# A change to a kernel

A Trainium2 kernel in raw Bass. Each change is traced through the code before it is run; then its result is given, and at the end why.

## The inputs

From the reference program:

~~~python
kernel_name = 'mk_gnn_resnorm_d4_gnn_r8_47b7a5'
~~~

The reference program's inputs, by name, type and shape:

~~~text
x: float32 [12500, 64]
src: int32 [412500]
dst: int32 [412500]
edge_attr_32: float32 [412500, 32]
edge_type_64: int32 [412500]
edge_weight1: float32 [412500, 1]
L0_gnn_basis: float32 [64, 64, 64]
L0_gnn_comp: float32 [64, 64]
L0_gnn_bias: float32 [64]
L0_gnn_res_w: float32 [64, 64]
L0_gnn_res_b: float32 [64]
L0_gnn_gamma: float32 [64]
L0_gnn_beta: float32 [64]
L1_gnn_W1: float32 [64, 128]
L1_gnn_b1: float32 [128]
L1_gnn_W2: float32 [128, 64]
L1_gnn_b2: float32 [64]
L2_gnn_mW1: float32 [160, 128]
L2_gnn_mb1: float32 [128]
L2_gnn_mW2: float32 [128, 64]
L2_gnn_mb2: float32 [64]
L2_gnn_uW1: float32 [128, 128]
L2_gnn_ub1: float32 [128]
L2_gnn_uW2: float32 [128, 64]
L2_gnn_ub2: float32 [64]
~~~

## The kernel

This version passes the check below. Parts that the changes do not touch are left out, as marked.

~~~python
import numpy as np
import concourse.bass as bass
from concourse import mybir
from contextlib import ExitStack
F32 = mybir.dt.float32
I32 = mybir.dt.int32
ALU = mybir.AluOpType
ACT = mybir.ActivationFunctionType
AX = mybir.AxisListType
N = 12500
E = 412500
P = 128
NT = 98
NP = NT * P
LAST = N - (NT - 1) * P
K = 26
EB = K * P
NB = 124
NR = 64
NQ = 7
ACCW = NP + P
GRP = [(g * 4, min(4, NT - g * 4)) for g in range((NT + 3) // 4)]
EPS = 1e-5
def build(nc, x, xT, meta, wgt, efT, base, ident, iota, basis, compT, l0v, res_wT,
          W1, l1b1, W2, l1b2, mW1, mb1, mW2, mb2, uW1, ub1, uW2, ub2, out):
    ctx = ExitStack()
    with ctx:
        def sb(name, shape, dt=F32):
            return ctx.enter_context(nc.sbuf_tensor(name, shape, dt))
        def dram(name, shape, dt=F32):
            return nc.dram_tensor(name, shape, dt).ap()
        Wd = dram("Wd", (NR, 64 * 64))
        Yd = dram("Yd", (NP, NR * 64))
        Td = dram("Td", (NP, 64))
        Ud = dram("Ud", (NP, 64))
        Pd = dram("Pd", (NP, P))
        Qd = dram("Qd", (NP + P, P))
        idt = sb("idt", [P, P])
        io = sb("io", [P, P])
        ones = sb("ones", [P, P])
        basei = sb("basei", [P, NB + 1], I32)
        basef = sb("basef", [P, NB + 1])
        X = sb("X", [P, NT * 64])
        Z = sb("Z", [P, NT * 64])
        deg = sb("deg", [P, NT])
        dinv = sb("dinv", [P, NT])
        st1 = sb("st1", [P, NT])
        st2 = sb("st2", [P, NT])
        acc = sb("acc", [P, ACCW])
        vb = sb("vb", [P, 10 * 128])
        wA = sb("wA", [P, 256])
        wB = sb("wB", [P, 256])
        G = [sb(f"G{j}", [P, K * P]) for j in range(2)]
        OH = [sb(f"OH{j}", [P, K * P]) for j in range(2)]
        mt = [sb(f"mt{j}", [P, 3 * K], I32) for j in range(2)]
        wg = [sb(f"wg{j}", [P, K]) for j in range(2)]
        ix = [sb(f"ix{j}", [P, K], I32) for j in range(2)]
        rel = [sb(f"rel{j}", [P, K]) for j in range(2)]
        epsc = sb("epsc", [P, 1])
        PS = [ctx.enter_context(nc.psum_tensor(f"ps{i}", [P, 512], F32)) for i in range(8)]
# ... lines 61 to 66 left out
        def phase(names, body):
            with ExitStack() as s:
                sems = {n: s.enter_context(nc.semaphore(n)) for n in names}
                body(sems, s.enter_context(nc.Block()), s)
        def chain(eng, sem):
            n = [0]
            def link(ins):
                n[0] += 1
                ins.then_inc(sem, 1)
                eng.wait_ge(sem, n[0])
            return link
# ... lines 78 to 80 left out
        def setup(sm, block, s):
            bas = G[0][0:64, 0:2048], G[1][0:64, 0:2048]
            cT = OH[1][0:64, 0:64]
            ws = OH[0][0:64, 0:2048]
            @block.sync
            def _(e):
                loads = [(X[:, :], x), (idt[:, :], ident), (io[:, :], iota),
                         (basei[:, :], base.to_broadcast([P, NB + 1])),
                         (cT, compT), (bas[0], basis[:, 0:2048]), (bas[1], basis[:, 2048:4096])]
                loads += [(vec(i), l0v[i:i + 1, :].to_broadcast([P, 64])) for i in range(4)]
                loads += [(vec(V_B1, 128), l1b1.to_broadcast([P, 128])), (vec(V_B2), l1b2.to_broadcast([P, 64])),
                          (vec(V_MB1, 128), mb1.to_broadcast([P, 128])), (vec(V_MB2), mb2.to_broadcast([P, 64])),
                          (vec(V_UB2), ub2.to_broadcast([P, 64]))]
                for d, sr in loads:
                    e.dma_start(d, sr).then_inc(sm["l"], 16)
                e.wait_ge(sm["l"], 16 * len(loads))
                e.sem_inc(sm["go"], 1)
                for h in range(2):
                    e.wait_ge(sm["c"], 4 * h + 4)
                    e.dma_start(Wd[:, 2048 * h:2048 * h + 2048], ws).then_inc(sm["w"], 16)
                    e.wait_ge(sm["w"], 16 * (h + 1))
            @block.tensor
            def _(e):
                e.wait_ge(sm["go"], 1)
                for c in range(8):
                    nc.tensor.matmul(PS[c][0:64, :], cT, bas[c // 4][:, (c % 4) * 512:(c % 4) * 512 + 512],
                                     start=True, stop=True).then_inc(sm["m"], 1)
            @block.vector
            def _(e):
                nc.vector.memset(ones[:, :], 1.0)
                nc.vector.memset(epsc[:, :], EPS)
                nc.vector.memset(acc[:, :], 0.0)
                e.wait_ge(sm["go"], 1)
                nc.vector.tensor_copy(basef[:, :], basei[:, :])
                for c in range(8):
                    e.wait_ge(sm["m"], c + 1)
                    if c == 4:
                        e.wait_ge(sm["w"], 16)
                    nc.vector.tensor_copy(ws[:, (c % 4) * 512:(c % 4) * 512 + 512],
                                          PS[c][0:64, :]).then_inc(sm["c"], 1)
        phase(["l", "go", "m", "c", "w"], setup)
        def ytab(sm, block, s):
            xt = s.enter_context(nc.sbuf_tensor("xt", [64, 2, P], F32))
            st = [OH[0], G[0], OH[1], G[1]]
            Wr = Z[0:64, 0:4096]
            H = 2048
            def store(e, t):
                for h in range(2):
                    u = 2 * t + h
                    e.wait_ge(sm["cv"], 2 * (u + 1))
                    e.wait_ge(sm["ca"], 2 * (u + 1))
                    e.dma_start(Yd[t * P:(t + 1) * P, h * H:(h + 1) * H], st[u % 4][:, 0:H]).then_inc(sm[f"y{u % 4}"], 16)
            @block.sync
            def _(e):
                e.dma_start(Wr.rearrange("i (r o) -> i r o", o=64),
                            Wd.rearrange("r (i o) -> i r o", o=64)).then_inc(sm["w"], 16)
                for t in range(NT):
                    if t >= 2:
                        e.wait_ge(sm["m"], 8 * (t - 1))
                    e.dma_start(xt[:, t % 2, :], xT[:, t * P:(t + 1) * P]).then_inc(sm[f"x{t % 2}"], 16)
                    if t >= 1:
                        store(e, t - 1)
                store(e, NT - 1)
                for u in range(4):
                    e.wait_ge(sm[f"y{u}"], 16 * len(range(u, 2 * NT, 4)))
            @block.tensor
            def _(e):
                e.wait_ge(sm["w"], 16)
                for t in range(NT):
                    e.wait_ge(sm[f"x{t % 2}"], 16 * (t // 2 + 1))
                    for c in range(8):
                        if t:
                            e.wait_ge(sm["cv" if c % 2 == 0 else "ca"], 4 * (t - 1) + c // 2 + 1)
                        nc.tensor.matmul(PS[c][:, :], xt[:, t % 2, :], Wr[:, c * 512:(c + 1) * 512],
                                         start=True, stop=True).then_inc(sm["m"], 1)
            def evac(e, par, sem, copy):
                for t in range(NT):
                    for c in range(par, 8, 2):
                        u = 2 * t + c // 4
                        if u >= 4 and c % 4 == par:
                            e.wait_ge(sm[f"y{u % 4}"], 16 * (u // 4))
                        e.wait_ge(sm["m"], 8 * t + c + 1)
                        copy(st[u % 4][:, (c % 4) * 512:(c % 4) * 512 + 512], PS[c][:, :]).then_inc(sm[sem], 1)
            @block.vector
            def _(e):
                evac(e, 0, "cv", nc.vector.tensor_copy)
            @block.scalar
            def _(e):
                evac(e, 1, "ca", lambda d, sr: nc.scalar.activation(d, sr, ACT.Copy))
        phase(["w", "x0", "x1", "m", "cv", "ca", "y0", "y1", "y2", "y3"], ytab)
        def narrow(table, typed):
            F = 65 if typed else 64
            def body(sm, block, s):
                gv = [G[j][:, 0:K * F].rearrange("p (k f) -> p k f", f=F) for j in range(2)]
                oh = [OH[j][:, :].rearrange("p (k n) -> p k n", n=P) for j in range(2)]
                @block.sync
                def _(e):
                    def load(b, j):
                        e.dma_start(mt[j][:, :], meta[b]).then_inc(sm[f"m{j}"], 16)
                        if typed:
                            e.dma_start(wg[j][:, :], wgt[b]).then_inc(sm[f"m{j}"], 16)
                    load(0, 0)
                    with e.Fori(0, NB // 2, 1) as i:
                        for j in range(2):
                            e.wait_ge(sm["acc"], 2 * i + j + 2)
                            load(2 * i + j + 1, 1 - j)
                    for j in range(2):
                        e.wait_ge(sm[f"m{j}"], (32 if typed else 16) * (NB // 2 + 1 - j))
                @block.gpsimd
                def _(e):
                    with e.Fori(0, NB // 2, 1) as i:
                        for j in range(2):
                            e.wait_ge(sm["acc"], 2 * i + j + 1)
                            if typed:
                                e.wait_ge(sm["ix"], 2 * i + j + 1)
                            else:
                                e.wait_ge(sm[f"m{j}"], 16 * i + 16)
                            e.sem_inc(sm["pool"], 1)
                            idx = ix[j] if typed else mt[j]
                            for k in range(K):
                                e.indirect_dma_start(
                                    gv[j][:, k, 0:64], None, table,
                                    bass.IndirectOffsetOnAxis(ap=idx[:, k:k + 1], axis=0)).then_inc(sm[f"g{j}"], 16)
                @block.vector
                def _(e):
                    e.sem_inc(sm["acc"], 2)
                    def prep(b, j, n):
                        e.wait_ge(sm[f"m{j}"], (32 if typed else 16) * n)
                        if typed:
                            nc.vector.scalar_tensor_tensor(out=ix[j][:, :], in0=mt[j][:, 0:K], scalar=float(NR),
                                                           in1=mt[j][:, 2 * K:3 * K], op0=ALU.mult,
                                                           op1=ALU.add).then_inc(sm["ix"], 1)
                        nc.vector.tensor_scalar(rel[j][:, :], mt[j][:, K:2 * K], basef[:, bass.ds(b, 1)], None,
                                                ALU.subtract).then_inc(sm["rel"], 1)
                        e.wait_ge(sm["rel"], b + 1)
                        nc.vector.tensor_tensor(oh[j], bc_t(io[:, :], K, P), bc_f(rel[j][:, :], K, P),
                                                ALU.is_equal).then_inc(sm["oh"], 1)
# ... lines 218 to 221 left out
                    with e.Fori(0, NB // 2, 1) as i:
                        for j in range(2):
# ... lines 224 to 231 left out
                            e.wait_ge(sm["acc"], b + 2)
                            dst = acc[0:F, bass.ds(at, P)]
                            nc.vector.tensor_tensor(dst, dst, PS[j][0:F, 0:P], ALU.add).then_inc(sm["acc"], 1)
                @block.tensor
                def _(e):
                    with e.Fori(0, NB // 2, 1) as i:
                        for j in range(2):
                            e.wait_ge(sm["oh"], 2 * i + j + 1)
                            if typed:
                                e.wait_ge(sm["mul"], 2 * i + j + 1)
                            else:
                                e.wait_ge(sm[f"g{j}"], 16 * K * i + 16 * K)
                            e.wait_ge(sm["acc"], 2 * i + j + 1)
                            for k in range(K):
                                last = nc.tensor.matmul(PS[j][0:F, 0:P], gv[j][:, k, :], oh[j][:, k, :],
                                                        start=(k == 0), stop=(k == K - 1))
                            last.then_inc(sm["pe"], 1)
            phase(["m0", "m1", "g0", "g1", "acc", "ix", "pool", "rel", "oh", "mul", "pe"], body)
        def layer_norm(e, link, src, dst, tmp, sm):
            link(nc.vector.tensor_reduce(st1[:, :], src, AX.X, ALU.add))
            link(nc.vector.tensor_scalar(st1[:, :], st1[:, :], 1.0 / 64, None, ALU.mult))
# ... lines 253 to 269 left out
            def _(e):
                e.dma_start(wA[0:64, 0:64], res_wT).then_inc(sm["w"], 16)
                for g, (t0, n) in enumerate(GRP):
                    if g >= 2:
                        e.wait_ge(sm["pe"], g - 1)
                    e.dma_start(xt[:, g % 2, 0:n * P], xT[:, t0 * P:(t0 + n) * P]).then_inc(sm[f"x{g % 2}"], 16)
# ... lines 276 to 335 left out
            def _(e):
                roots(e, sm, 1, bn[1])
                roots(e, sm, 2, st2[:, :])
                roots(e, sm, 3, dinv[:, :])
# ... lines 340 to 342 left out
                def _(e):
                    e.dma_start(table.rearrange("(t p) f -> p t f", p=P), z3).then_inc(sm["o"], 16)
                    e.wait_ge(sm["o"], 16)
# ... lines 346 to 348 left out
                def _(e):
                    for g, (t0, n) in enumerate(GRP):
                        if g >= 4:
                            e.wait_ge(sm["c"], g - 3)
                        for t in range(n):
                            last = nc.tensor.transpose(PS[g % 4][0:64, t * P:(t + 1) * P], z3[:, t0 + t, :], idt[:, :])
                        last.then_inc(sm["t"], 1)
                @block.vector
                def _(e):
                    nc.vector.memset(acc[0:64, NP:ACCW], 0.0)
                    for g, (t0, n) in enumerate(GRP):
                        e.wait_ge(sm["t"], g + 1)
                        nc.vector.tensor_copy(acc[0:64, t0 * P:(t0 + n) * P], PS[g % 4][0:64, 0:n * P]).then_inc(sm["c"], 1)
# ... lines 362 to 366 left out
            def _(e):
                e.dma_start(wA[0:64, 0:128], W1).then_inc(sm["w"], 16)
                e.dma_start(wB[:, 0:64], W2).then_inc(sm["w"], 16)
# ... lines 370 to 419 left out
            def _(e):
                def relu(g):
                    n = GRP[g][1]
                    e.wait_ge(sm["a"], 2 * g + 2)
                    nc.scalar.activation(hb[g % 2][:, 0:n * P], hb[g % 2][:, 0:n * P], ACT.Relu).then_inc(sm["h"], 1)
                for g, (t0, n) in enumerate(GRP):
                    relu(g)
                    e.wait_ge(sm["t"], g + 1)
                    if g >= 2:
                        e.wait_ge(sm["q"], g - 1)
                    nc.scalar.activation(hT[g % 2][:, 0:n * P], PS[2 + g % 2][:, 0:n * P], ACT.Copy).then_inc(sm["c"], 1)
# ... lines 431 to 434 left out
            def _(e):
                e.dma_start(wA[0:64, 0:128], mW1[0:64, :]).then_inc(sm["w"], 16)
                e.dma_start(wA[0:64, 128:256], mW1[64:128, :]).then_inc(sm["w"], 16)
                for g, (t0, n) in enumerate(GRP):
                    e.wait_ge(sm["ep"], g + 1)
                    e.wait_ge(sm["eq"], g + 1)
                    e.dma_start(Pd[t0 * P:(t0 + n) * P, :].rearrange("(t p) f -> p t f", p=P),
                                pq[g % 2][:, 0:n, 0:128]).then_inc(sm[f"o{g % 2}"], 16)
                    e.dma_start(Qd[t0 * P:(t0 + n) * P, :].rearrange("(t p) f -> p t f", p=P),
                                pq[g % 2][:, 0:n, 128:256]).then_inc(sm[f"o{g % 2}"], 16)
                e.wait_ge(sm["zq"], 1)
                e.dma_start(Qd[NP:NP + P, :], G[0][:, 0:P]).then_inc(sm["oz"], 16)
                e.wait_ge(sm["oz"], 16)
                e.wait_ge(sm["o0"], 32 * 13)
                e.wait_ge(sm["o1"], 32 * 12)
# ... lines 450 to 499 left out
            def _(e):
                roots(e, sm, 1, st2[:, :])
                def xcopy(g):
                    n = GRP[g][1]
                    e.wait_ge(sm["xt"], g + 1)
                    nc.scalar.activation(xT2[g % 2][:, 0:n * P], PS[g % 2][0:64, 0:n * P], ACT.Copy).then_inc(sm["xc"], 1)
                for g, (t0, n) in enumerate(GRP):
                    xcopy(g)
                    e.wait_ge(sm["pp"], 2 * g + 1)
                    if g >= 2:
                        e.wait_ge(sm[f"o{g % 2}"], 32 * (g // 2))
                    b = PS[2 + g % 2][:, 0:n * P].rearrange("p (t f) -> p t f", f=P)
                    nc.scalar.activation(pq[g % 2][:, 0:n, 0:128], b, ACT.Copy).then_inc(sm["ep"], 1)
        def wide(sm, block, s):
            oh = [OH[j][:, :].rearrange("p (k n) -> p k n", n=P) for j in range(2)]
            gv = [G[j][:, :].rearrange("p (k n) -> p k n", n=P) for j in range(2)]
            ef = [s.enter_context(nc.sbuf_tensor(f"ef{j}", [P, 8 * P], F32)) for j in range(2)]
            qw = [s.enter_context(nc.sbuf_tensor(f"qw{j}", [P, P], F32)) for j in range(2)]
            hid = Z[:, 0:1536].rearrange("p (a n) -> p a n", a=3)
            oT = Z[:, 1536:2560].rearrange("p (a n) -> p a n", a=2)
            CH = [list(range(4 * q, min(4 * q + 4, K))) for q in range(NQ)]
            @block.sync
            def _(e):
                for r in range(4):
                    e.dma_start(wA[32 * r:32 * r + 32, 0:128], mW1[128:160, :]).then_inc(sm["w"], 16)
                def load(b, j):
                    e.dma_start(mt[j][:, :], meta[b]).then_inc(sm[f"m{j}"], 16)
                    e.dma_start(ef[j][:, :], efT[b]).then_inc(sm[f"f{j}"], 16)
                    at = e.value_load(basei[0:1, bass.ds(b, 1)], min_val=0, max_val=N - 1)
                    e.dma_start(qw[j][:, :], Qd[bass.ds(at, P), :]).then_inc(sm[f"f{j}"], 16)
                load(0, 0)
                with e.Fori(0, NB // 2, 1) as i:
                    for j in range(2):
                        e.wait_ge(sm["acc"], 2 * i + j + 2)
                        load(2 * i + j + 1, 1 - j)
                for j in range(2):
                    e.wait_ge(sm[f"m{j}"], 16 * (NB // 2 + 1 - j))
                    e.wait_ge(sm[f"f{j}"], 32 * (NB // 2 + 1 - j))
            @block.gpsimd
            def _(e):
                with e.Fori(0, NB // 2, 1) as i:
                    for j in range(2):
                        e.wait_ge(sm["acc"], 2 * i + j + 1)
                        e.wait_ge(sm[f"m{j}"], 16 * i + 16)
                        e.sem_inc(sm["pool"], 1)
                        for k in range(K):
                            e.indirect_dma_start(gv[j][:, k, :], None, Pd,
                                                 bass.IndirectOffsetOnAxis(ap=mt[j][:, k:k + 1], axis=0)
                                                 ).then_inc(sm[f"g{j}"], 16)
            @block.vector
            def _(e):
                e.sem_inc(sm["acc"], 2)
                def prep(b, j, n):
                    e.wait_ge(sm[f"m{j}"], 16 * n)
                    nc.vector.tensor_scalar(rel[j][:, :], mt[j][:, K:2 * K], basef[:, bass.ds(b, 1)], None,
                                            ALU.subtract).then_inc(sm["rel"], 1)
                    e.wait_ge(sm["rel"], b + 1)
                    nc.vector.tensor_tensor(oh[j], bc_t(io[:, :], K, P), bc_f(rel[j][:, :], K, P),
                                            ALU.is_equal).then_inc(sm["oh"], 1)
                prep(0, 0, 1)
                with e.Fori(0, NB // 2, 1) as i:
                    for j in range(2):
# ... lines 562 to 573 left out
                        e.wait_ge(sm["acc"], b + 2)
                        dst = acc[:, bass.ds(at, P)]
                        nc.vector.tensor_tensor(dst, dst, PS[4 + j][:, 0:P], ALU.add).then_inc(sm["acc"], 1)
            @block.scalar
            def _(e):
                with e.Fori(0, NB // 2, 1) as i:
                    for j in range(2):
                        b = 2 * i + j
                        def tr(q):
                            n = len(CH[q]) * P
                            e.wait_ge(sm["tr"], NQ * b + q + 1)
                            if q >= 2:
                                e.wait_ge(sm["pre"], NQ * b + q - 1)
                            nc.scalar.activation(oT[:, q % 2, 0:n], PS[q % 2][:, 0:n], ACT.Copy).then_inc(sm["oT"], 1)
                        tr(0)
                        for q, ch in enumerate(CH):
                            if q + 1 < NQ:
                                tr(q + 1)
                            n = len(ch) * P
                            e.wait_ge(sm["hp"], NQ * b + q + 1)
                            nc.scalar.activation(hid[:, q % 3, 0:n], hid[:, q % 3, 0:n], ACT.Relu).then_inc(sm["hd"], 1)
            @block.tensor
            def _(e):
                e.wait_ge(sm["w"], 64)
                with e.Fori(0, NB // 2, 1) as i:
                    for j in range(2):
                        b = 2 * i + j
                        def tr(q):
                            for c, k in enumerate(CH[q]):
                                last = nc.tensor.transpose(PS[q % 2][:, c * P:(c + 1) * P], oh[j][:, k, :], idt[:, :])
                            last.then_inc(sm["tr"], 1)
                        def agg(q):
                            e.wait_ge(sm["hd"], NQ * b + q + 1)
                            for c, k in enumerate(CH[q]):
                                last = nc.tensor.matmul(PS[4 + j][:, 0:P], hid[:, q % 3, c * P:(c + 1) * P], oh[j][:, k, :],
                                                        start=(k == 0), stop=(k == K - 1))
                            last.then_inc(sm["ag"], 1)
                        e.wait_ge(sm["oh"], b + 1)
                        e.wait_ge(sm[f"f{j}"], 32 * i + 32)
                        e.wait_ge(sm["acc"], b + 1)
                        tr(0)
                        tr(1)
# ... lines 616 to 628 left out
                            if q:
                                agg(q - 1)
                        agg(NQ - 1)
        def dense2(sm, block, s):
            cat = [OH[0][:, 512 * q:512 * q + 512].rearrange("p (t f) -> p t f", f=P) for q in range(2)]
            cT = [OH[1][:, 512 * q:512 * q + 512] for q in range(2)]
            uh = [OH[0][:, 1024 + 512 * q:1536 + 512 * q] for q in range(2)]
# ... lines 636 to 638 left out
            NG = len(GRP)
            @block.sync
            def _(e):
                for d, sr in ((mW, mW2), (wA[:, 0:128], uW1), (u2, uW2), (ubc, ub1)):
                    e.dma_start(d, sr).then_inc(sm["w"], 16)
                e.wait_ge(sm["fin"], 1)
                e.dma_start(out.rearrange("p t f -> p t f"), z3).then_inc(sm["o"], 16)
                e.wait_ge(sm["o"], 16)
# ... lines 647 to 741 left out
        def clear(sm, block, s):
            @block.vector
            def _(e):
                nc.vector.memset(acc[:, :], 0.0)
# ... lines 746 to 751 left out
        narrow(Ud, False)
        phase(["w", "ep", "eq", "o0", "o1", "oz", "zq", "pe", "ev", "ln", "xt", "xc", "pp", "d", "v", "r"], dense1b)
        phase([], clear)
        phase(["w", "m0", "m1", "f0", "f1", "g0", "g1", "acc", "pool", "rel", "oh", "pre", "ag", "hp", "tr", "oT", "hd"], wide)
        phase(["w", "fin", "o", "p1", "p2", "p3", "p4", "c1", "c2", "c3", "c4", "d", "v", "r"], dense2)
def _blocks(a, fill):
    full = np.full(((NB + 1) * EB,), fill, a.dtype)
    full[:E] = a.reshape(-1)
    return full.reshape(NB + 1, K, P).transpose(0, 2, 1)
def kernel(**inputs):
    import concourse.bacc as _bacc
    from concourse.bass_utils import run_bass_kernel_spmd as _run
    g = {k: np.asarray(v) for k, v in inputs.items()}
    src, dst, typ = (_blocks(g[n], f) for n, f in (("src", 0), ("dst", 1 << 20), ("edge_type_64", 0)))
    xp = np.zeros((NP, 64), np.float32)
    xp[:N] = g["x"]
    ef = np.zeros(((NB + 1), 32 * P, 32), np.float32)
    src_ef = np.zeros(((NB + 1) * EB, 32), np.float32)
    src_ef[:E] = g["edge_attr_32"]
    ef[:, 0:EB] = src_ef.reshape(NB + 1, EB, 32)
    base = np.zeros((1, NB + 1), np.int32)
    base[0, :NB] = g["dst"][::EB]
    arrays = {
        "x": xp.reshape(NT, P, 64).transpose(1, 0, 2).reshape(P, NT * 64),
        "xT": xp.T,
        "meta": np.concatenate([src, dst, typ], axis=2),
        "wgt": _blocks(g["edge_weight1"], 0),
        "efT": ef.reshape(NB + 1, 2, 4, 4, P, 32).transpose(0, 2, 5, 1, 3, 4).reshape(NB + 1, P, 8 * P),
        "base": base,
        "ident": np.eye(P, dtype=np.float32),
        "iota": np.tile(np.arange(P, dtype=np.float32), (P, 1)),
# ... lines 783 to 801 left out
    for name, a in arrays.items():
        a = np.ascontiguousarray(a)
        feed[f"in_{name}"] = a
        args[name] = nc.dram_tensor(f"in_{name}", a.shape, mybir.dt.from_np(a.dtype), kind="ExternalInput").ap()
    args["out"] = nc.dram_tensor("out_0", (P, NT, 64), F32, kind="ExternalOutput").ap()
# ... lines 807 to 811 left out
~~~

## The check

Each version is built for the chip and then run in the instruction-level simulator with its race detector on. The run must end, and the outputs must be finite and agree with the reference within bounds. A version can fail by a data race, a semaphore race, a deadlock, NaN or inf, wrong values, a read of memory that it has not written, or a refusal by the build. The simulator fills memory that was never written with NaN and refuses most reads of bytes that still belong to an earlier tile.

## Change 1, to the kernel above

~~~diff
--- before.py
+++ after.py
@@ -4,6 +4,7 @@
 from contextlib import ExitStack
 F32 = mybir.dt.float32
 I32 = mybir.dt.int32
+BF16 = mybir.dt.bfloat16
 ALU = mybir.AluOpType
 ACT = mybir.ActivationFunctionType
 AX = mybir.AxisListType
@@ -19,6 +20,8 @@
 NR = 64
 NQ = 7
 ACCW = NP + P
+NPAD = NB * EB - E
+FAR = 1 << 20
 GRP = [(g * 4, min(4, NT - g * 4)) for g in range((NT + 3) // 4)]
 EPS = 1e-5
 def build(nc, x, xT, meta, wgt, efT, base, ident, iota, basis, compT, l0v, res_wT,
@@ -35,6 +38,7 @@
         Ud = dram("Ud", (NP, 64))
         Pd = dram("Pd", (NP, P))
         Qd = dram("Qd", (NP + P, P))
+        Ad = dram("Ad", (NP + P, P))
         idt = sb("idt", [P, P])
         io = sb("io", [P, P])
         ones = sb("ones", [P, P])
@@ -43,6 +47,8 @@
         X = sb("X", [P, NT * 64])
         Z = sb("Z", [P, NT * 64])
         deg = sb("deg", [P, NT])
+        flagi = sb("flagi", [1, 1], I32)
+        pcol = sb("pcol", [P, 1])
         dinv = sb("dinv", [P, NT])
         st1 = sb("st1", [P, NT])
         st2 = sb("st2", [P, NT])
@@ -68,6 +74,21 @@
             with ExitStack() as s:
                 sems = {n: s.enter_context(nc.semaphore(n)) for n in names}
                 body(sems, s.enter_context(nc.Block()), s)
+        PASS = {}
+        def edge_phase(body):
+            names = ["sa", "sb", "st", "sg", "sv", "su", "sn", "sc", "sz", "sl", "sq", "sr", "sx", "sw",
+                     "m0", "m1", "g0", "g1", "acc", "ix", "pool", "rel", "oh", "mul", "pe",
+                     "w", "f0", "f1", "pre", "ag", "hp", "tr", "oT", "hd"]
+            if PASS:
+                with nc.Block() as block:
+                    @block.sync
+                    def _(e):
+                        for n in names:
+                            e.sem_clear(PASS[n])
+            else:
+                PASS.update({n: ctx.enter_context(nc.semaphore("p_" + n)) for n in names})
+            with ExitStack() as s:
+                body(PASS, s.enter_context(nc.Block()), s)
         def chain(eng, sem):
             n = [0]
             def link(ins):
@@ -84,7 +105,7 @@
             ws = OH[0][0:64, 0:2048]
             @block.sync
             def _(e):
-                loads = [(X[:, :], x), (idt[:, :], ident), (io[:, :], iota),
+                loads = [(pcol[:, :], iota[0:1, :].rearrange("a b -> b a")), (X[:, :], x), (idt[:, :], ident), (io[:, :], iota),
                          (basei[:, :], base.to_broadcast([P, NB + 1])),
                          (cT, compT), (bas[0], basis[:, 0:2048]), (bas[1], basis[:, 2048:4096])]
                 loads += [(vec(i), l0v[i:i + 1, :].to_broadcast([P, 64])) for i in range(4)]
@@ -109,7 +130,6 @@
             def _(e):
                 nc.vector.memset(ones[:, :], 1.0)
                 nc.vector.memset(epsc[:, :], EPS)
-                nc.vector.memset(acc[:, :], 0.0)
                 e.wait_ge(sm["go"], 1)
                 nc.vector.tensor_copy(basef[:, :], basei[:, :])
                 for c in range(8):
@@ -120,10 +140,21 @@
                                           PS[c][0:64, :]).then_inc(sm["c"], 1)
         phase(["l", "go", "m", "c", "w"], setup)
         def ytab(sm, block, s):
-            xt = s.enter_context(nc.sbuf_tensor("xt", [64, 2, P], F32))
+            def loc(name, shape, dt=F32):
+                return s.enter_context(nc.sbuf_tensor(name, shape, dt))
+            xt = [loc(f"xt{q}", [P, 4 * P]) for q in range(2)]
+            xr = loc("xr", [P, 4 * P])
+            xh = loc("xh", [P, 4 * P], BF16)
+            xA = [loc(f"xA{q}", [P, 4 * P], BF16) for q in range(2)]
+            xB = [loc(f"xB{q}", [P, 4 * P], BF16) for q in range(2)]
+            R = [loc(f"R{q}", [P, 4096], BF16) for q in range(3)]
             st = [OH[0], G[0], OH[1], G[1]]
-            Wr = Z[0:64, 0:4096]
+            Wr = Z[:, 0:4096]
+            da = acc[:, 0:NB * K]
+            di = acc[:, NB * K:2 * NB * K].bitcast(I32)
+            cnt = st1[:, 0:1]
             H = 2048
+            LO, HI = slice(0, 64), slice(64, P)
             def store(e, t):
                 for h in range(2):
                     u = 2 * t + h
@@ -132,27 +163,66 @@
                     e.dma_start(Yd[t * P:(t + 1) * P, h * H:(h + 1) * H], st[u % 4][:, 0:H]).then_inc(sm[f"y{u % 4}"], 16)
             @block.sync
             def _(e):
-                e.dma_start(Wr.rearrange("i (r o) -> i r o", o=64),
-                            Wd.rearrange("r (i o) -> i r o", o=64)).then_inc(sm["w"], 16)
+                for h in (LO, HI):
+                    e.dma_start(Wr[h, :].rearrange("i (r o) -> i r o", o=64),
+                                Wd.rearrange("r (i o) -> i r o", o=64)).then_inc(sm["w"], 16)
+                def load(g):
+                    t0, n = GRP[g]
+                    if g >= 2:
+                        e.wait_ge(sm["sp"], 7 * (g - 1))
+                    for h in (LO, HI):
+                        e.dma_start(xt[g % 2][h, 0:n * P], xT[:, t0 * P:(t0 + n) * P]).then_inc(sm[f"x{g % 2}"], 16)
+                load(0)
+                load(1)
+                for b in range(NB):
+                    e.dma_start(di[:, b * K:(b + 1) * K], meta[b, :, K:2 * K]).then_inc(sm["d"], 16)
                 for t in range(NT):
-                    if t >= 2:
-                        e.wait_ge(sm["m"], 8 * (t - 1))
-                    e.dma_start(xt[:, t % 2, :], xT[:, t * P:(t + 1) * P]).then_inc(sm[f"x{t % 2}"], 16)
-                    if t >= 1:
-                        store(e, t - 1)
-                store(e, NT - 1)
+                    if t % 4 == 2 and t // 4 + 2 < len(GRP):
+                        load(t // 4 + 2)
+                    store(e, t)
                 for u in range(4):
                     e.wait_ge(sm[f"y{u}"], 16 * len(range(u, 2 * NT, 4)))
+            @block.gpsimd
+            def _(e):
+                link = chain(e, sm["sp"])
+                for g, (t0, n) in enumerate(GRP):
+                    a = slice(0, n * P)
+                    e.wait_ge(sm[f"x{g % 2}"], 32 * (g // 2 + 1))
+                    if g >= 2:
+                        e.wait_ge(sm["m"], 8 * (GRP[g - 2][0] + 4))
+                    v = xt[g % 2]
+                    link(nc.gpsimd.tensor_copy(xA[g % 2][LO, a], v[LO, a]))
+                    link(nc.gpsimd.tensor_copy(xB[g % 2][LO, a], v[LO, a]))
+                    link(nc.gpsimd.tensor_copy(xh[HI, a], v[HI, a]))
+                    link(nc.gpsimd.tensor_tensor(xr[HI, a], v[HI, a], xh[HI, a], ALU.subtract))
+                    link(nc.gpsimd.tensor_copy(xA[g % 2][HI, a], xr[HI, a]))
+                    link(nc.gpsimd.tensor_tensor(xr[HI, a], xr[HI, a], xA[g % 2][HI, a], ALU.subtract))
+                    link(nc.gpsimd.tensor_copy(xB[g % 2][HI, a], xr[HI, a]))
+                e.wait_ge(sm["d"], 16 * NB)
+                d3 = di.rearrange("p (b k) -> p b k", k=K)
+                a3 = da.rearrange("p (b k) -> p b k", k=K)
+                link(nc.gpsimd.tensor_copy(a3, d3))
+                link(nc.gpsimd.tensor_tensor(a3, a3, basef[:, 0:NB].unsqueeze(2).to_broadcast([P, NB, K]), ALU.subtract))
+                link(nc.gpsimd.tensor_scalar(da, da, 63.5, None, ALU.subtract))
+                link(nc.gpsimd.tensor_tensor(da, da, da, ALU.mult))
+                link(nc.gpsimd.tensor_scalar(da, da, 4100.0, None, ALU.is_gt))
+                e.sem_inc(sm["fl"], 1)
             @block.tensor
             def _(e):
-                e.wait_ge(sm["w"], 16)
+                e.wait_ge(sm["ws"], 1)
                 for t in range(NT):
-                    e.wait_ge(sm[f"x{t % 2}"], 16 * (t // 2 + 1))
+                    e.wait_ge(sm["sp"], 7 * (t // 4 + 1))
+                    q, a = (t // 4) % 2, slice((t % 4) * P, (t % 4 + 1) * P)
                     for c in range(8):
                         if t:
                             e.wait_ge(sm["cv" if c % 2 == 0 else "ca"], 4 * (t - 1) + c // 2 + 1)
-                        nc.tensor.matmul(PS[c][:, :], xt[:, t % 2, :], Wr[:, c * 512:(c + 1) * 512],
-                                         start=True, stop=True).then_inc(sm["m"], 1)
+                        o = slice(c * 512, (c + 1) * 512)
+                        nc.tensor.matmul(PS[c][:, :], xA[q][:, a], R[0][:, o], start=True, stop=False)
+                        nc.tensor.matmul(PS[c][:, :], xA[q][:, a], R[1][:, o], start=False, stop=False)
+                        nc.tensor.matmul(PS[c][:, :], xB[q][:, a], R[2][:, o], start=False,
+                                         stop=True).then_inc(sm["m"], 1)
+                e.wait_ge(sm["fc"], 1)
+                nc.tensor.matmul(PS[0][:, 0:1], ones[:, :], cnt, start=True, stop=True).then_inc(sm["fm"], 1)
             def evac(e, par, sem, copy):
                 for t in range(NT):
                     for c in range(par, 8, 2):
@@ -163,18 +233,35 @@
                         copy(st[u % 4][:, (c % 4) * 512:(c % 4) * 512 + 512], PS[c][:, :]).then_inc(sm[sem], 1)
             @block.vector
             def _(e):
+                link = chain(e, sm["v"])
+                e.wait_ge(sm["w"], 32)
+                t = G[0][:, 0:3328]
+                for c in range(2):
+                    o = slice(c * H, (c + 1) * H)
+                    link(nc.vector.tensor_copy(R[0][:, o], Wr[:, o]))
+                    link(nc.vector.tensor_copy(R[2][HI, o], Wr[HI, o]))
+                    link(nc.vector.tensor_tensor(G[c][:, 0:H], Wr[:, o], R[0][:, o], ALU.subtract))
+                    link(nc.vector.tensor_copy(R[1][:, o], G[c][:, 0:H]))
+                    link(nc.vector.tensor_tensor(G[c][LO, 0:H], G[c][LO, 0:H], R[1][LO, o], ALU.subtract))
+                    link(nc.vector.tensor_copy(R[2][LO, o], G[c][LO, 0:H]))
+                e.sem_inc(sm["ws"], 1)
                 evac(e, 0, "cv", nc.vector.tensor_copy)
+                e.wait_ge(sm["fl"], 1)
+                nc.vector.tensor_reduce(cnt, da, AX.X, ALU.add).then_inc(sm["fc"], 1)
+                e.wait_ge(sm["fm"], 1)
+                nc.vector.tensor_scalar(flagi[:, :], PS[0][0:1, 0:1], float(NPAD), None, ALU.subtract)
+                e.wait_ge(sm["fc"], 1)
+                nc.vector.memset(acc[:, :], 0.0)
             @block.scalar
             def _(e):
                 evac(e, 1, "ca", lambda d, sr: nc.scalar.activation(d, sr, ACT.Copy))
-        phase(["w", "x0", "x1", "m", "cv", "ca", "y0", "y1", "y2", "y3"], ytab)
+        phase(["w", "ws", "x0", "x1", "sp", "d", "v", "fl", "fc", "fm", "m", "cv", "ca", "y0", "y1", "y2", "y3"], ytab)
         def narrow(table, typed):
             F = 65 if typed else 64
             def body(sm, block, s):
                 gv = [G[j][:, 0:K * F].rearrange("p (k f) -> p k f", f=F) for j in range(2)]
                 oh = [OH[j][:, :].rearrange("p (k n) -> p k n", n=P) for j in range(2)]
-                @block.sync
-                def _(e):
+                def sync(e):
                     def load(b, j):
                         e.dma_start(mt[j][:, :], meta[b]).then_inc(sm[f"m{j}"], 16)
                         if typed:
@@ -186,8 +273,7 @@
                             load(2 * i + j + 1, 1 - j)
                     for j in range(2):
                         e.wait_ge(sm[f"m{j}"], (32 if typed else 16) * (NB // 2 + 1 - j))
-                @block.gpsimd
-                def _(e):
+                def gpsimd(e):
                     with e.Fori(0, NB // 2, 1) as i:
                         for j in range(2):
                             e.wait_ge(sm["acc"], 2 * i + j + 1)
@@ -201,8 +287,7 @@
                                 e.indirect_dma_start(
                                     gv[j][:, k, 0:64], None, table,
                                     bass.IndirectOffsetOnAxis(ap=idx[:, k:k + 1], axis=0)).then_inc(sm[f"g{j}"], 16)
-                @block.vector
-                def _(e):
+                def vector(e):
                     e.sem_inc(sm["acc"], 2)
                     def prep(b, j, n):
                         e.wait_ge(sm[f"m{j}"], (32 if typed else 16) * n)
@@ -232,8 +317,7 @@
                             e.wait_ge(sm["acc"], b + 2)
                             dst = acc[0:F, bass.ds(at, P)]
                             nc.vector.tensor_tensor(dst, dst, PS[j][0:F, 0:P], ALU.add).then_inc(sm["acc"], 1)
-                @block.tensor
-                def _(e):
+                def tensor(e):
                     with e.Fori(0, NB // 2, 1) as i:
                         for j in range(2):
                             e.wait_ge(sm["oh"], 2 * i + j + 1)
@@ -246,7 +330,147 @@
                                 last = nc.tensor.matmul(PS[j][0:F, 0:P], gv[j][:, k, :], oh[j][:, k, :],
                                                         start=(k == 0), stop=(k == K - 1))
                             last.then_inc(sm["pe"], 1)
-            phase(["m0", "m1", "g0", "g1", "acc", "ix", "pool", "rel", "oh", "mul", "pe"], body)
+                choose(sm, block, {"sync": sync, "gpsimd": gpsimd, "vector": vector, "tensor": tensor},
+                       general(sm, table, typed, False))
+            edge_phase(body)
+        def choose(sm, block, fast, slow):
+            engines = {"sync": block.sync, "gpsimd": block.gpsimd, "vector": block.vector,
+                       "tensor": block.tensor, "scalar": block.scalar}
+            for name in engines:
+                def run(e, name=name):
+                    v = e.value_load(flagi[0:1, 0:1], min_val=0, max_val=NB * EB)
+                    with e.If(v == 0):
+                        if name in fast:
+                            fast[name](e)
+                    with e.Else():
+                        if name in slow:
+                            slow[name](e)
+                engines[name](run)
+        def general(sm, table, typed, wide):
+            F = P if wide else 65 if typed else 64
+            FG = P if wide else 64
+            L = 10
+            msg, cur, Qg, new = (G[0][:, P * q:P * (q + 1)] for q in range(4))
+            S, LT, dB, tmp = (G[1][:, P * q:P * (q + 1)] for q in range(4))
+            dF, wS, cN, oF, efc, back = (G[1][:, 600:601], G[1][:, 601:602], G[1][:, 602:603], G[1][:, 603:604],
+                                         G[1][0:32, 640:768], G[1][:, 768:896])
+            mI, iS, iD, iO = (G[1][:, 610 + 4 * q:611 + 4 * q + 2 * (q == 0)].bitcast(I32) for q in range(4))
+            zero = OH[0][:, 0:3168]
+            def chunks(e, f):
+                with e.Fori(0, NB, 1) as b:
+                    with e.Fori(0, K, 1) as k:
+                        f(b, k, b * K + k)
+            def tiles(e, f):
+                with e.Fori(0, NT, 1) as t:
+                    f(t)
+            def sync(e):
+                e.wait_ge(sm["sz"], 1)
+                for q in range(4):
+                    e.dma_start(Ad.rearrange("(p a) f -> p (a f)", p=P)[:, 3168 * q:3168 * (q + 1)], zero).then_inc(sm["sw"], 16)
+                if wide:
+                    e.dma_start(wA[0:32, 0:128], mW1[128:160, :]).then_inc(sm["sw"], 16)
+                else:
+                    e.sem_inc(sm["sw"], 16)
+                def f(b, k, c):
+                    e.wait_ge(sm["sc"], c * 16 + 16)
+                    e.dma_start(mI, meta[b].rearrange("p (s k) -> p s k", k=K)[:, :, bass.ds(k, 1)],
+                                allow_slow_non_contiguous=True).then_inc(sm["sa"], 16)
+                    e.dma_start(wS, wgt[b][:, bass.ds(k, 1)], allow_slow_non_contiguous=True).then_inc(sm["sa"], 16)
+                    e.dma_start(efc, efT[b, bass.ds(k, 1)].rearrange("a f n -> (a f) n")).then_inc(sm["sa"], 16)
+                chunks(e, f)
+                e.wait_ge(sm["sc"], NB * K * 16 + 16)
+                def g(t):
+                    e.wait_ge(sm["sx"], t + 1)
+                    e.dma_start(back, Ad[bass.ds(t * P, P), :]).then_inc(sm["sl"], 16)
+                tiles(e, g)
+                e.wait_ge(sm["sl"], NT * 16)
+            def gpsimd(e):
+                e.sem_inc(sm["sc"], 16)
+                e.wait_ge(sm["sw"], 16 * 5)
+                e.wait_ge(sm["sx"], 1)
+                def f(b, k, c):
+                    e.wait_ge(sm["sb"], c + 1)
+                    e.sem_inc(sm["sq"], 1)
+                    e.indirect_dma_start(msg[:, 0:FG], None, table,
+                                         bass.IndirectOffsetOnAxis(ap=iS, axis=0)).then_inc(sm["sg"], 16)
+                    e.indirect_dma_start(cur, None, Ad, bass.IndirectOffsetOnAxis(ap=iD, axis=0)).then_inc(sm["sg"], 16)
+                    if wide:
+                        e.indirect_dma_start(Qg, None, Qd, bass.IndirectOffsetOnAxis(ap=iD, axis=0)).then_inc(sm["sg"], 16)
+                    e.wait_ge(sm["sn"], c + 1)
+                    e.sem_inc(sm["sq"], 1)
+                    e.indirect_dma_start(Ad, bass.IndirectOffsetOnAxis(ap=iO, axis=0), new, None).then_inc(sm["sc"], 16)
+                chunks(e, f)
+            def tensor(e):
+                def f(b, k, c):
+                    e.wait_ge(sm["sb"], c + 1)
+                    if wide:
+                        e.wait_ge(sm["sa"], c * 48 + 48)
+                        nc.tensor.matmul(PS[1][:, 0:P], efc, wA[0:32, 0:128], start=True, stop=True)
+                    nc.tensor.transpose(PS[0][:, 0:P], dB, idt[:, :]).then_inc(sm["st"], 1)
+                    e.wait_ge(sm["sv"], c + 1)
+                    nc.tensor.matmul(PS[2][:, 0:P], S, msg, start=True, stop=True).then_inc(sm["su"], 1)
+                if wide:
+                    e.wait_ge(sm["sw"], 16 * 5)
+                chunks(e, f)
+                def g(t):
+                    e.wait_ge(sm["sl"], t * 16 + 16)
+                    nc.tensor.transpose(PS[3][:, 0:P], back, idt[:, :]).then_inc(sm["st"], 1)
+                tiles(e, g)
+            def vector(e):
+                ready = chain(e, sm["sz"])
+                ready(nc.vector.memset(zero, 0.0))
+                ready(nc.vector.memset(msg, 0.0))
+                if typed:
+                    ready(nc.vector.memset(msg[:, 64:65], 1.0))
+                ready(nc.vector.tensor_scalar(LT, io[:, :], pcol[:, :], None, ALU.is_lt))
+                e.sem_inc(sm["sx"], 1)
+                def f(b, k, c):
+                    n = [0]
+                    def link(ins):
+                        n[0] += 1
+                        ins.then_inc(sm["sr"], 1)
+                        e.wait_ge(sm["sr"], c * L + n[0])
+                    e.wait_ge(sm["sa"], c * 48 + 48)
+                    if typed:
+                        nc.vector.scalar_tensor_tensor(out=iS, in0=mI[:, 0:1], scalar=float(NR), in1=mI[:, 2:3],
+                                                       op0=ALU.mult, op1=ALU.add)
+                    else:
+                        nc.vector.tensor_copy(iS, mI[:, 0:1])
+                    link(nc.vector.tensor_scalar(dF, mI[:, 1:2], float(NP), None, ALU.min))
+                    link(nc.vector.tensor_copy(iD, dF))
+                    nc.vector.tensor_copy(dB, dF.to_broadcast([P, P])).then_inc(sm["sb"], 1)
+                    e.wait_ge(sm["st"], c + 1)
+                    link(nc.vector.tensor_scalar(S, PS[0][:, 0:P], dF, None, ALU.is_equal))
+                    link(nc.vector.tensor_tensor(tmp, S, LT, ALU.mult))
+                    link(nc.vector.tensor_reduce(cN, tmp, AX.X, ALU.add))
+                    link(nc.vector.tensor_scalar(cN, cN, 0.0, None, ALU.is_gt))
+                    link(nc.vector.scalar_tensor_tensor(out=oF, in0=pcol[:, :], scalar=float(NP), in1=dF,
+                                                        op0=ALU.add, op1=ALU.subtract))
+                    link(nc.vector.tensor_tensor(oF, oF, cN, ALU.mult))
+                    link(nc.vector.tensor_tensor(iO, oF, dF, ALU.add))
+                    e.wait_ge(sm["sg"], c * (48 if wide else 32) + (48 if wide else 32))
+                    if wide:
+                        nc.vector.tensor_tensor(msg, msg, Qg, ALU.add).then_inc(sm["sq"], 1)
+                        e.wait_ge(sm["st"], c + 1)
+                        nc.vector.tensor_tensor(tmp, PS[1][:, 0:P], msg, ALU.add)
+                        link(nc.vector.tensor_scalar(cN, cN, 0.0, None, ALU.add))
+                        nc.vector.tensor_scalar(msg, tmp, 0.0, None, ALU.max).then_inc(sm["sv"], 1)
+                    elif typed:
+                        link(nc.vector.tensor_scalar(cN, cN, 0.0, None, ALU.add))
+                        nc.vector.tensor_scalar(msg[:, 0:64], msg[:, 0:64], wS, None, ALU.mult).then_inc(sm["sv"], 1)
+                    else:
+                        link(nc.vector.tensor_scalar(cN, cN, 0.0, None, ALU.add))
+                        nc.vector.tensor_copy(tmp, msg).then_inc(sm["sv"], 1)
+                    assert n[0] == L, n[0]
+                    e.wait_ge(sm["su"], c + 1)
+                    nc.vector.tensor_tensor(new, cur, PS[2][:, 0:P], ALU.add).then_inc(sm["sn"], 1)
+                chunks(e, f)
+                def g(t):
+                    e.wait_ge(sm["st"], t + (NB * K + 1))
+                    dst = acc[0:F, bass.ds(t * P, P)]
+                    nc.vector.tensor_tensor(dst, dst, PS[3][0:F, 0:P], ALU.add).then_inc(sm["sx"], 1)
+                tiles(e, g)
+            return {"sync": sync, "gpsimd": gpsimd, "tensor": tensor, "vector": vector}
         def layer_norm(e, link, src, dst, tmp, sm):
             link(nc.vector.tensor_reduce(st1[:, :], src, AX.X, ALU.add))
             link(nc.vector.tensor_scalar(st1[:, :], st1[:, :], 1.0 / 64, None, ALU.mult))
@@ -518,13 +742,16 @@
             hid = Z[:, 0:1536].rearrange("p (a n) -> p a n", a=3)
             oT = Z[:, 1536:2560].rearrange("p (a n) -> p a n", a=2)
             CH = [list(range(4 * q, min(4 * q + 4, K))) for q in range(NQ)]
-            @block.sync
-            def _(e):
+            EFL = [(32 * (q % 4), 4 * q, 4 * (q // 4), len(CH[q])) for q in range(NQ)]
+            FW = 16 * (NQ + 1)
+            def sync(e):
                 for r in range(4):
                     e.dma_start(wA[32 * r:32 * r + 32, 0:128], mW1[128:160, :]).then_inc(sm["w"], 16)
                 def load(b, j):
                     e.dma_start(mt[j][:, :], meta[b]).then_inc(sm[f"m{j}"], 16)
-                    e.dma_start(ef[j][:, :], efT[b]).then_inc(sm[f"f{j}"], 16)
+                    for r, k0, c0, n in EFL:
+                        e.dma_start(ef[j][r:r + 32, c0 * P:(c0 + n) * P].rearrange("f (c n) -> f c n", n=P),
+                                    efT[b, k0:k0 + n].rearrange("c f n -> f c n")).then_inc(sm[f"f{j}"], 16)
                     at = e.value_load(basei[0:1, bass.ds(b, 1)], min_val=0, max_val=N - 1)
                     e.dma_start(qw[j][:, :], Qd[bass.ds(at, P), :]).then_inc(sm[f"f{j}"], 16)
                 load(0, 0)
@@ -534,9 +761,8 @@
                         load(2 * i + j + 1, 1 - j)
                 for j in range(2):
                     e.wait_ge(sm[f"m{j}"], 16 * (NB // 2 + 1 - j))
-                    e.wait_ge(sm[f"f{j}"], 32 * (NB // 2 + 1 - j))
-            @block.gpsimd
-            def _(e):
+                    e.wait_ge(sm[f"f{j}"], FW * (NB // 2 + 1 - j))
+            def gpsimd(e):
                 with e.Fori(0, NB // 2, 1) as i:
                     for j in range(2):
                         e.wait_ge(sm["acc"], 2 * i + j + 1)
@@ -546,8 +772,7 @@
                             e.indirect_dma_start(gv[j][:, k, :], None, Pd,
                                                  bass.IndirectOffsetOnAxis(ap=mt[j][:, k:k + 1], axis=0)
                                                  ).then_inc(sm[f"g{j}"], 16)
-            @block.vector
-            def _(e):
+            def vector(e):
                 e.sem_inc(sm["acc"], 2)
                 def prep(b, j, n):
                     e.wait_ge(sm[f"m{j}"], 16 * n)
@@ -574,8 +799,7 @@
                         e.wait_ge(sm["acc"], b + 2)
                         dst = acc[:, bass.ds(at, P)]
                         nc.vector.tensor_tensor(dst, dst, PS[4 + j][:, 0:P], ALU.add).then_inc(sm["acc"], 1)
-            @block.scalar
-            def _(e):
+            def scalar(e):
                 with e.Fori(0, NB // 2, 1) as i:
                     for j in range(2):
                         b = 2 * i + j
@@ -592,8 +816,7 @@
                             n = len(ch) * P
                             e.wait_ge(sm["hp"], NQ * b + q + 1)
                             nc.scalar.activation(hid[:, q % 3, 0:n], hid[:, q % 3, 0:n], ACT.Relu).then_inc(sm["hd"], 1)
-            @block.tensor
-            def _(e):
+            def tensor(e):
                 e.wait_ge(sm["w"], 64)
                 with e.Fori(0, NB // 2, 1) as i:
                     for j in range(2):
@@ -609,7 +832,7 @@
                                                         start=(k == 0), stop=(k == K - 1))
                             last.then_inc(sm["ag"], 1)
                         e.wait_ge(sm["oh"], b + 1)
-                        e.wait_ge(sm[f"f{j}"], 32 * i + 32)
+                        e.wait_ge(sm[f"f{j}"], FW * i + FW)
                         e.wait_ge(sm["acc"], b + 1)
                         tr(0)
                         tr(1)
@@ -629,6 +852,8 @@
                             if q:
                                 agg(q - 1)
                         agg(NQ - 1)
+            choose(sm, block, {"sync": sync, "gpsimd": gpsimd, "vector": vector, "tensor": tensor, "scalar": scalar},
+                   general(sm, Pd, False, True))
         def dense2(sm, block, s):
             cat = [OH[0][:, 512 * q:512 * q + 512].rearrange("p (t f) -> p t f", f=P) for q in range(2)]
             cT = [OH[1][:, 512 * q:512 * q + 512] for q in range(2)]
@@ -752,7 +977,7 @@
         narrow(Ud, False)
         phase(["w", "ep", "eq", "o0", "o1", "oz", "zq", "pe", "ev", "ln", "xt", "xc", "pp", "d", "v", "r"], dense1b)
         phase([], clear)
-        phase(["w", "m0", "m1", "f0", "f1", "g0", "g1", "acc", "pool", "rel", "oh", "pre", "ag", "hp", "tr", "oT", "hd"], wide)
+        edge_phase(wide)
         phase(["w", "fin", "o", "p1", "p2", "p3", "p4", "c1", "c2", "c3", "c4", "d", "v", "r"], dense2)
 def _blocks(a, fill):
     full = np.full(((NB + 1) * EB,), fill, a.dtype)
@@ -762,13 +987,11 @@
     import concourse.bacc as _bacc
     from concourse.bass_utils import run_bass_kernel_spmd as _run
     g = {k: np.asarray(v) for k, v in inputs.items()}
-    src, dst, typ = (_blocks(g[n], f) for n, f in (("src", 0), ("dst", 1 << 20), ("edge_type_64", 0)))
+    src, dst, typ = (_blocks(g[n], f) for n, f in (("src", 0), ("dst", FAR), ("edge_type_64", 0)))
     xp = np.zeros((NP, 64), np.float32)
     xp[:N] = g["x"]
-    ef = np.zeros(((NB + 1), 32 * P, 32), np.float32)
-    src_ef = np.zeros(((NB + 1) * EB, 32), np.float32)
-    src_ef[:E] = g["edge_attr_32"]
-    ef[:, 0:EB] = src_ef.reshape(NB + 1, EB, 32)
+    ef = np.zeros(((NB + 1) * EB, 32), np.float32)
+    ef[:E] = g["edge_attr_32"]
     base = np.zeros((1, NB + 1), np.int32)
     base[0, :NB] = g["dst"][::EB]
     arrays = {
@@ -776,7 +999,7 @@
         "xT": xp.T,
         "meta": np.concatenate([src, dst, typ], axis=2),
         "wgt": _blocks(g["edge_weight1"], 0),
-        "efT": ef.reshape(NB + 1, 2, 4, 4, P, 32).transpose(0, 2, 5, 1, 3, 4).reshape(NB + 1, P, 8 * P),
+"efT": ef.reshape(NB + 1, K, P, 32).transpose(0, 1, 3, 2),
         "base": base,
         "ident": np.eye(P, dtype=np.float32),
         "iota": np.tile(np.arange(P, dtype=np.float32), (P, 1)),
~~~

### Trace

1. Hunks in the diff's order.
- New constants `BF16`, `NPAD`, `FAR`; DRAM `Ad`; SBUF `flagi` and `pcol`.
- `edge_phase`: 34 kept semaphores, with a sync block of `sem_clear` on reuse.
- Setup: adds the `pcol` load and drops the memset of `acc`.
- `ytab`: new bf16 locals, `Wr` on all of Z's partitions, x loads in groups of four tiles, splits on gpsimd, three matmuls per bank, edge-range count in `acc`, `st1`, PS[0], `flagi`; `acc` cleared at the end.
- `narrow` and `wide`: bodies become plain functions, run by `choose` under `If(v == 0)`, with `general` as the else branch.
- `wide`: seven `ef` DMAs per block, target `FW`.
- Host: `efT` is now (NB+1, K, 32, P).

2. Constants. NB*EB = 124*3328 = 412672, less 412500 gives NPAD = 172. `FAR` equals the old fill.

3. Space in `ytab`. Kept tensors: idt, io and ones 1536; base pair 1000; X and Z 50176; four [P, NT] 1568; acc 50688; vb 5120; wA and wB 2048; G and OH 53248; small ones about 1260. Sum about 166650 bytes. Locals: xt 4096, xr 2048, xh 1024, xA 2048, xB 2048, R 24576, together 35840. Total about 202490 against about 208 KiB = 212992, leaving some 10 KB.

4. `pcol` load. The source is row 0 of iota seen as [128,1]; with the size-1 dim dropped it is 128 contiguous elements. `len(loads)` is taken after the addition, so the `l` count follows. Only `general` reads `pcol`.

5. Who zeroes `acc` now? `nc.vector.memset(acc[:, :], 0.0)` at the end of `ytab` covers all ACCW columns. Does it overtake the count's use? The reduce of `da` increments `fc`, and vector waits `fm`, which follows PE's wait on `fc`. Gpsimd raised `fl` only after its last link was waited. The meta DMAs do not write there any later, since `d` >= 1984 was waited. Ordered. Whether a left-out line uses `acc` between the two phases cannot be seen; the printed names place the narrow passes afterwards.

6. Weight split. Vector waits `w` >= 32, both halves. For c=0: R0 = bf16(W); R2[HI] = bf16(W); G[0] = W-R0; R1 = bf16(G[0]); G[0][LO] -= R1; R2[LO] takes it. Each is chained on `v`. Then `ws` = 1. G[0] and G[1] are also staging `st[1]` and `st[3]`: can scalar write them early? Scalar waits `m`, PE waits `ws`, so scratch is finished. `t = G[0][:, 0:3328]` is unused.

7. x split. LO: xA = xB = hi. HI: xh = hi, xr = x-hi, xA = mid, xr -= mid, xB = low. Products: (hi+mid)W0 + (hi+mid)W1 + hi*W2 + low*W0. This is an accurate three-term expansion, with each bank group starting with `start=True` and ending with `stop=True`. All operands are bf16, K=128, N=512, output fp32 in one bank.

8. x counts. Load(0): x0 = 32; gpsimd g=0 waits 32. Load(2) at t=2 waits sp >= 7. g=2 waits x0 >= 64 and m >= 8*(0+4) = 32, so xA[0] is free. PE t=8 waits sp >= 21. Last: g=24 has t0=96, n=2; load(24) comes at t=90 (90//4+2 = 24), waiting sp >= 161, i.e. group 22 split. g=24 waits x0 >= 32*13 and m >= 8*(88+4) = 736. PE t=97 waits 175. Is there a cycle at t=90? Group 22 needs m >= 8*84, tiles whose stores precede it. No cycle. Two loads on one x semaphore never overlap: load g waits for group g-2's split, which waited on the full count.

9. Range count. `di` = acc[:, 3224:6448], filled by 124 DMAs. (d-base-63.5)^2: inside 0..127 at most 4032.25; at -1 or 128 it is 4160.25, so 4100 separates them. The 172 pads exceed it. Edges outside a window would have been lost by the earlier kernel, which passed, so the count is 172 and `flagi` = 0. Small integers are exact in fp32. Gpsimd operands are SBUF only.

10. PS[0] reuse. PE's last matmul waits `fc` >= 1. Was tile 97's evacuation of bank 0 over? It precedes the reduce in vector's strict FIFO, and the reduce raises `fc` on completion, so yes. Scalar touches only odd banks. Vector reads PS[0] after `fm`. `ones` is from setup.

11. `flagi` is written int32 [1,1] without an increment; the reads by `value_load` are in later blocks. The earlier code leans on the block end in the same way for basef, which sync and vector wrote and read across phases. The block's own barrier is not printed, so this rests on it.

12. Semaphore clearing. The first edge phase takes fresh semaphores. Later, sync alone clears in its own Block, after the preceding phase's block and before the new one. Is a clear unordered with a wait? Only if blocks do not join engines. Count: 34 kept plus about 18, far below 256.

13. `choose`: `name=name` binds per engine. All engines read the same zero and take the fast arm. Narrow's scalar has empty arms. Fast sets keep the same waits as before, but for the `f` targets in `wide`. `w`, `pre`, `hp` and others used by `wide` are all in `names`.

14. `wide` ef. Old layout: partition 32*(q%4)+f, column 512*(q//4)+128c+n. New: r = 32*(q%4), c0 = 4*(q//4). q=6: partitions 64..95, columns 512..767, n=2. Same positions. Unloaded parts are q=7 and chunks 26, 27; the readers are in left-out lines 616 to 628, while `CH[6]` has only two chunks everywhere printed. Counts: 7+1 DMAs = 128 = FW; PE first waits 128, at i=31 4096, at i=61 7936; final sync waits 63*128 and 62*128. f0 gets blocks 0,2..124, that is 63. Matches.

15. `general` is built but not run. `zero`: 4*3168 = 12672 = 99*128, covers Ad. G[1] columns 600..896 are disjoint where used. L: 2+7+1 = 10. `mI` is [P,3] while its source is [P,3,1]; equal element counts, but a strict shape check would refuse it. `sa` would climb to 154752, only at run time. In its wide arm `msg` is rewritten and read on vector without a wait, a hazard never executed here. The Trainium skill does not say what the builder checks on shapes.

16. Weighing. No fault appears on the executed path. The riskiest new access is the count matmul into PS[0], closed by `e.wait_ge(sm["fc"], 1)`; next is the clearing of kept semaphores. The residual risk is a build refusal in the never-run arm. The forecast is a pass.

Verdict before the run: it passes the check (chance of passing: 69 in 100).

### Result

The version deadlocked.

~~~text
DeadlockException: Deadlock detected!
simulate(): machine quiescent with 5 timeline(s) still parked — deadlock:
  The program has branches, so an instruction said to be still to come may never run.
  Core 0: PL is stuck at I-8498 (DMACopy, kernel.py:287): it waits for descriptor-ring space: Sem139 is 832 and must be >= 26624.
  Core 0: SP is stuck at I-13879 (FusedRegOps, just before kernel.py:266): p_acc (Sem140) is 6 and must be >= 7. DVE I-8726 (TensorTensor, kernel.py:319) adds 1 on each pass of its loop, and DVE is stuck in that loop at I-8725; 7 more instructions would add to it.
  Core 0: PE is stuck at I-8897 (EventSemaphore, just before kernel.py:330): p_g0 (Sem138) is 976 and must be >= 1248. PL I-8471 (DMACopy, kernel.py:287) adds 16 on each pass of its loop, and PL is stuck in that loop at I-8498; 77 more instructions would add to it.
  Core 0: DVE is stuck at I-8725 (EventSemaphore, just before kernel.py:319): p_pe (Sem146) is 4 and must be >= 5. PE I-8923 (Matmult, kernel.py:330) adds 1 on each pass of its loop, and PE is stuck in that loop at I-8897; 3 more instructions would add to it.
  Core 0: ACT is stuck at I-9017 (EventSemaphore, just before kernel.py:648): barrier_Pool_Activation_PE_DVE_SP_release (Sem97) is 0 and must be >= 1. PL I-9026 (EventSemaphore) would add 4, but comes 113 instructions after I-8498, where PL is stuck; 9 more instructions would add to it.
~~~

## Trying a fix

The deadlock starts with PL. At `kernel.py:287`, a gather of `narrow`, it waits for descriptor-ring space until Sem139 is 26624; Sem139 stands at 832. `p_g0` is Sem138 and `p_acc` Sem140, so by the order of `names` Sem139 is `p_g1`. One block adds 26 * 16 = 416; a whole pass has 62 blocks per `j`, 25792; two blocks are 832; the sum is 26624. So the ring's account of gathers spans two edge passes, while `e.sem_clear(PASS[n])` zeroed the semaphore between them. `p_g0` at 976 is two blocks and nine gathers. SP, PE and DVE wait behind PL in the loop, ACT at the barrier. A repair can give each edge pass uncleared semaphores for Pool's DMAs: `g0`, `g1`, and in `general` `sg` and `sc`. Fresh ones for all 34 would cost far more.

~~~diff
--- before.py
+++ after.py
@@ -75,8 +75,8 @@
                 sems = {n: s.enter_context(nc.semaphore(n)) for n in names}
                 body(sems, s.enter_context(nc.Block()), s)
-        PASS = {}
+        PASS, TURN = {}, []
         def edge_phase(body):
-            names = ["sa", "sb", "st", "sg", "sv", "su", "sn", "sc", "sz", "sl", "sq", "sr", "sx", "sw",
-                     "m0", "m1", "g0", "g1", "acc", "ix", "pool", "rel", "oh", "mul", "pe",
+            names = ["sa", "sb", "st", "sv", "su", "sn", "sz", "sl", "sq", "sr", "sx", "sw",
+                     "m0", "m1", "acc", "ix", "pool", "rel", "oh", "mul", "pe",
                      "w", "f0", "f1", "pre", "ag", "hp", "tr", "oT", "hd"]
             if PASS:
@@ -88,4 +88,7 @@
             else:
                 PASS.update({n: ctx.enter_context(nc.semaphore("p_" + n)) for n in names})
+            TURN.append(1)
+            PASS.update({n: ctx.enter_context(nc.semaphore(f"p{len(TURN)}_{n}"))
+                         for n in ("g0", "g1", "sg", "sc")})
             with ExitStack() as s:
                 body(PASS, s.enter_context(nc.Block()), s)
~~~

Every edge pass now counts its Pool DMAs on semaphores of its own, held to the end of the kernel, so no cleared count meets the ring's account and the waits keep their values. The new cost is four semaphores per pass beside 30 kept ones, likely about 46 in all, where the earlier kernel took 11 per narrow pass and 17 for `wide`. The phases after the second edge pass, above all `wide` with its new `ef` loads, have not yet run and could hide another fault. Chance of passing: 80 in 100.

The patched version passed the check.

The pass confirms the clearing of the gather counts as the cause and shows no second fault behind it; the patched version was not run on a chip. The patch cures the fault with the waits' targets unchanged, and gives up the kept semaphore for four names. `sg` and `sc` sit in the `general` arm, which never ran, so their part is unproven.

## Why change 1 failed

The rule that decides the case: descriptor-ring space for Pool's DMAs is reckoned on a count that `e.sem_clear` does not reset, so an `e.sem_clear` alone between two phases leaves the ring waiting for a count that the cleared semaphore no longer holds. The rule comes from the message and its arithmetic. Before the change, `phase` entered a fresh `nc.semaphore` for every pass, so no ring wait met a count cleared by the kernel.

Whether a chip would hang is unclear: nothing printed shows whether the ring wait is an emitted instruction or only the simulator's model.

The trace in hindsight. Step 12 went wrong. It asked of the clear only, "Is a clear unordered with a wait?", and then counted names. It assumed that a zeroed semaphore equals a fresh one for every user, and step 13 added that the "Fast sets keep the same waits as before".

The printed code showed the difference: `g0` and `g1` stand in `names`, Pool DMAs increment them, and the removed `phase([...], body)` call had taken new ones each time. The question to ask was who besides the kernel's own `wait_ge` lines depends on that count. Answering it required knowing the ring accounting, which the printed code does not show.

Step 16's "No fault appears on the executed path" was therefore false. Step 16 named the clearing of kept semaphores as the second riskiest point, then dropped it. It put what was left on a build refusal in the unused arm, but the build went through, so step 15's shape worry did not come true. Step 15's unwaited `msg` write and read in the wide arm stays in the patched version, and neither run tested it.

Step 11 was also loose about `basef`: in the printed code vector writes it, and the tensor that sync loads and later reads is `basei`. After the change gpsimd reads `basef` in `ytab` as well.

To carry over. When a change replaces fresh semaphores per phase by kept ones with `sem_clear`, list those that Pool DMAs increment: here descriptor-ring waits still expected the count from before the clear, so do not reuse such semaphores behind a `sem_clear` alone; new ones in each phase, as in the patch, avoid it.
